# A change to a kernel

A Trainium2 kernel in raw Bass. Each change is traced through the code before it is run; then its result is given, and at the end why.

## The inputs

From the reference program:

~~~python
kernel_name = 'mk_conv_seq_d4_conv_nhwc768_r2_ee526c'
~~~

The reference program's inputs, by name, type and shape:

~~~text
x: float32 [2, 64, 64, 384]
L0_conv_w1: float32 [2, 8, 48, 48]
L0_conv_b1: float32 [2, 8, 48]
L0_conv_w2: float32 [2, 8, 48, 48]
L0_conv_b2: float32 [2, 8, 48]
L1_conv_ln1_g: float32 [384]
L1_conv_ln1_b: float32 [384]
L1_conv_ln2_g: float32 [384]
L1_conv_ln2_b: float32 [384]
L1_conv_w1: float32 [2, 8, 48, 48]
L1_conv_b1: float32 [2, 8, 48]
L1_conv_w2: float32 [2, 8, 48, 48]
L1_conv_b2: float32 [2, 8, 48]
L1_conv_mlp_w1: float32 [384, 1536]
L1_conv_mlp_b1: float32 [1536]
L1_conv_mlp_w2: float32 [1536, 384]
L1_conv_mlp_b2: float32 [384]
L2_conv_w1r: float32 [48, 48]
L2_conv_w1i: float32 [48, 48]
L2_conv_b1: float32 [48, 2]
L2_conv_w2r: float32 [48, 48]
L2_conv_w2i: float32 [48, 48]
L2_conv_b2: float32 [48, 2]
L3_conv_w1: float32 [8, 48, 48, 2]
L3_conv_b1: float32 [8, 48, 2]
L3_conv_w2: float32 [8, 48, 48, 2]
L3_conv_b2: float32 [8, 48, 2]
~~~

## The kernel

This version passes the check below. Parts that the changes do not touch are left out, as marked.

~~~python
from contextlib import ExitStack
import concourse.bass as bass
from concourse import mybir
ALU = mybir.AluOpType
ACT = mybir.ActivationFunctionType
F32 = mybir.dt.float32
F32R = mybir.dt.float32r
P = 128
BATCH, SIDE, CHANNELS = 2, 64, 384
BLOCKS, BLOCK = 8, 48
PAIR = 2 * BLOCK
PAIRS = CHANNELS // PAIR
HALF = SIDE // 2
HIDDEN = 4 * CHANNELS
KC, HC = CHANNELS // P, HIDDEN // P
# ... lines 16 to 18 left out
WPART = 2 * CHANNELS
WPARTS = KC * HIDDEN // WPART
# ... lines 21 to 25 left out
SPAN = BATCH * HALF
CHAN = 8
CHUNKS = BLOCK // CHAN
ROWCHUNK = 8
ROWCHUNKS = SIDE // ROWCHUNK
# ... lines 31 to 38 stand in the diff
MIX = SIDE + BLOCK
SECOND, BIAS = ROWS, ROWS + PAIR
W_COLS = BIAS + 1
MINUS = W_COLS
W_ALL = W_COLS + BLOCK
W_STEPS = 9
class Layer:
    def __init__(self, index, kh, forward, act, shrink, norm):
        self.index, self.kh, self.forward = index, kh, forward
        self.act, self.shrink, self.norm = act, shrink, norm
# ... lines 49 to 53 left out
        self.f1_at = [0, 1, 3, 5, 7, 8] if self.full else [0, 1, 3, 4, 6, 7]
# ... lines 55 to 59 left out
LAYER = [Layer(0, SIDE, 1.0, ACT.Relu, True, False),
# ... lines 61 to 63 left out
SEGMENTS = [(0, BLOCKS), (BLOCKS, 2 * BLOCKS), (2 * BLOCKS, 4 * BLOCKS)]
UNITS = LAYERS * PAIRS
def layer_of(g):
    return LAYER[g // BLOCKS]
# ... lines 68 to 71 left out
def buffer_of(unit):
    return unit % 3 if unit < 2 * PAIRS else (unit - 2 * PAIRS) % 3
def uses_before(unit):
    return sum(buffer_of(n) == buffer_of(unit) for n in range(unit))
# ... lines 76 to 91 left out
def build(nc, x, consts, spectral, ln1, cols, w1, w2, b2, out):
    with ExitStack() as ctx:
        def sb(name, shape):
            return ctx.enter_context(nc.sbuf_tensor(name, shape, F32))
        def sbr(name, shape):
            return ctx.enter_context(nc.sbuf_tensor(name, shape, F32R))
        def sem(name):
            return ctx.enter_context(nc.semaphore(name))
        after = [nc.dram_tensor(f"after_{n}", (BATCH, SIDE * SIDE, CHANNELS), F32).ap() for n in range(4)]
        layer_in = [x, after[0], after[2], after[3]]
        layer_out = [after[0], after[1], after[3], out]
        const = sb("const", [P, C_COLS])
        lnrow = sb("lnrow", [P, 2, CHANNELS])
        colp = sb("colp", [P, HC + 2 * KC])
        stat = sb("stat", [P, 4, 6])
        mv = sb("mv", [P, SIDE, 2])
        rstd = sb("rstd", [P, SIDE])
        mv2 = sb("mv2", [P, 2, 4, 2])
        rstd2 = sb("rstd2", [P, 2, 4])
        power = sb("power", [P, 1])
        eps = sb("eps", [P, 1])
        counts = sb("counts", [P, 4])
        d6h, d6l = sbr("d6h", [P, 2, P]), sbr("d6l", [P, 2, P])
        w1h = sbr("w1h", [P, KC * HIDDEN])
        xs = [sb("xs0", [P, SIDE, PAIR])]
        with ExitStack() as scope:
# ... lines 118 to 131 stand in the diff
            vh, vl = sb("vh", [P, SIDE, BLOCK], F32R), sb("vl", [P, SIDE, BLOCK], F32R)
            wstage = sb("wstage", [P, 2, W_COLS])
            w = [sb(f"w{n}", [P, 2, W_ALL]) for n in range(2)]
            wh = [sb(f"wh{n}", [P, 2, ROWS], F32R) for n in range(2)]
            wl = [sb(f"wl{n}", [P, 2, ROWS], F32R) for n in range(2)]
        with ExitStack() as scope:
            def sb(name, shape, dtype=F32):
                return scope.enter_context(nc.sbuf_tensor(name, shape, dtype))
            om = sb("om", [P, 2, 4, CHANNELS])
            mth = sb("mth", [P, 2, KC, TOKENS], F32R)
            with nc.sbuf_tensor("w1raw", [P, KC * HIDDEN], F32) as w1raw:
# ... lines 143 to 148 left out
            with nc.sbuf_tensor("w2raw", [P, KC * HIDDEN], F32) as w2raw:
# ... lines 150 to 154 left out
            mt = sb("mt", [P, KC, TOKENS])
            mtl = sb("mtl", [P, 2, KC, TOKENS], F32R)
            gh = sb("gh", [P, 4, TOKENS], F32R)
        ps = ctx.enter_context(nc.psum_tensor("ps", [P, 8, 512], F32))
# ... lines 159 to 165 stand in the diff
        x_first = sem("x_first")
        w_loaded, w_ready = sem("w_loaded"), sem("w_ready")
        f1_done, f2_done, m1_done, m2_done = sem("f1_done"), sem("f2_done"), sem("m1_done"), sem("m2_done")
        f5_done, f6_done = sem("f5_done"), sem("f6_done")
# ... lines 170 to 177 stand in the diff
        w2_loaded, w2_high, w2_low = sem("w2_loaded"), sem("w2_high"), sem("w2_low")
        m_loaded = [sem("m_loaded0"), sem("m_loaded1")]
        m_stored = [sem("m_stored0"), sem("m_stored1")]
        st2_done, mv2_ready, rs2_step, rstd2_ready = sem("st2_done"), sem("mv2_ready"), sem("rs2_step"), sem("rstd2_ready")
        xh_ready, skip_ready = sem("xh_ready"), sem("skip_ready")
        turned, mt_ready, mt_high, mt_low = sem("turned"), sem("mt_ready"), sem("mt_high"), sem("mt_low")
        mm1_done, g_ready, g_high, g_low = sem("mm1_done"), sem("g_ready"), sem("g_high"), sem("g_low")
        mm2_done, om_ready = sem("mm2_done"), sem("om_ready")
        def basis(col, width=P):
            return const[:, col:col + width]
# ... lines 188 to 200 stand in the diff
        @block.sync
        def _(sp):
            def load_weights(unit):
                layer, i = unit // PAIRS, unit % PAIRS
                sp.dma_start(wstage[0:MIX, :, :],
                             spectral[layer].rearrange("(g k) p n -> p g k n", k=2)[:, i]).then_inc(w_loaded, 16)
            def load_rows(unit, b, part):
                sp.dma_start(xs[buffer_of(unit)][b * SIDE:(b + 1) * SIDE, part * PART_ROWS:(part + 1) * PART_ROWS, :],
                             image(layer_in[unit // PAIRS], b, part * PART_ROWS, PART_ROWS, unit)
                             ).then_inc(x_loaded[buffer_of(unit)], 16)
# ... lines 211 to 214 left out
            def store_unit(unit):
                for part in range(PARTS):
                    sp.wait_ge(res_ready, ROWCHUNKS * (2 * unit + 1) + PART_ROWS // ROWCHUNK * (part + 1))
                    for b in range(BATCH):
                        sp.dma_start(image(layer_out[unit // PAIRS], b, part * PART_ROWS, PART_ROWS, unit),
                                     xs[buffer_of(unit)][b * SIDE:(b + 1) * SIDE,
                                                         part * PART_ROWS:(part + 1) * PART_ROWS, :]
                                     ).then_inc(stored[buffer_of(unit)], 16)
            def wait_stored(unit):
                sp.wait_ge(stored[buffer_of(unit)], LOADS * (uses_before(unit) + 1))
            def split_loads():
                for m in range(WPARTS):
                    if m:
                        sp.wait_ge(wpart_high, m)
                    sp.dma_start(wraw[:, :], w1[m // 2 * P:(m // 2 + 1) * P, m % 2 * WPART:(m % 2 + 1) * WPART]
                                 ).then_inc(wpart_loaded, 16)
            def units(first, last):
                for unit in range(first, last):
# ... lines 233 to 240 stand in the diff
                                     w2.rearrange("(k p) n -> p k n", p=P)).then_inc(w2_loaded, 16)
                    store_unit(unit)
                    if unit == 2 * PAIRS - 3:
                        wait_stored(unit)
                        sp.dma_start(w1raw[:, :].rearrange("p (k n) -> p k n", k=KC),
                                     w1.rearrange("(k p) n -> p k n", p=P)).then_inc(w1_loaded, 16)
                    elif unit + 3 < last:
                        wait_stored(unit)
                        if unit < PAIRS:
                            sp.wait_ge(st_done, SIDE * (unit + 1))
                        load_unit(unit + 3)
            def token_mlp_moves():
                wait_stored(2 * PAIRS - 2)
                wait_stored(2 * PAIRS - 1)
                for r in range(2):
                    sp.dma_start(xm[:, r], tile_view(after[1], r)).then_inc(m_loaded[r], 16)
                sp.dma_start(b2row[:, :], b2.partition_broadcast(P)).then_inc(s_wts, 16)
                def body(i, last):
                    for r in range(2):
                        if last and r == 1:
                            for n in range(2):
                                sp.wait_ge(m_stored[n], 16 * (TILES // 2 - 1))
                            for b in range(BATCH):
                                for part in range(PARTS if b == 0 else PARTS - 1):
                                    load_rows(2 * PAIRS, b, part)
                        sp.wait_ge(om_ready, 4 * (r + 1) + i * 8)
                        sp.dma_start(tile_view(after[2], 2 * i + r), om[:, r]).then_inc(m_stored[r], 16)
                        if not last:
                            sp.dma_start(xm[:, r], tile_view(after[1], 2 * i + (2 + r))).then_inc(m_loaded[r], 16)
                iterate(sp, TILES // 2, body)
# ... lines 271 to 280 stand in the diff
                             ).then_inc(x_loaded[0], 16 * PARTS)
            load_unit(1)
            sp.wait_ge(w_ready, W_STEPS)
            load_weights(1)
            load_unit(2)
# ... lines 286 to 291 stand in the diff
            load_unit(2 * PAIRS + 1)
            load_unit(2 * PAIRS + 2)
            sp.wait_ge(w_ready, W_STEPS * (2 * PAIRS + 1))
            load_weights(2 * PAIRS + 1)
            units(2 * PAIRS, 4 * PAIRS)
            for unit in range(4 * PAIRS - 3, 4 * PAIRS):
                wait_stored(unit)
        @block.tensor
        def _(pe):
            def f1(g, k):
                L = layer_of(g)
# ... lines 303 to 335 stand in the diff
                unit = g // 2
                if t == 0 and g % 2 == 0:
                    pe.wait_ge(w_ready, W_STEPS * (unit + 1))
                n = groups_before(g) + t
                pe.wait_ge(zf_low, n + 1)
                width = L.groups[t][1] * L.kh
                for m, (weight, data) in enumerate([(wh, zfh), (wh, zfl), (wl, zfh)]):
                    mm = pe.matmul(ps[0:ROWS, M1_BANK, 0:width], weight[unit % 2][0:MIX, g % 2, :],
                                   data[0:MIX, n % 2, 0:width], start=m == 0, stop=m == 2)
                mm.then_inc(m1_done, 1)
            def m2(g, t):
                L = layer_of(g)
                n = groups_before(g) + t
                pe.wait_ge(h_ready, n + 1)
                if n >= 1:
                    pe.wait_ge(u_ready, n)
                mix = w[g // 2 % 2]
                start, size = L.groups[t]
                for c in range(size):
                    for a in range(2):
                        col = SECOND + a * BLOCK if start + c < SPAN else (MINUS, SECOND)[a]
# ... lines 357 to 360 left out
            def f5(g, k):
                L = layer_of(g)
                n = CHUNKS * g + k
                if k == 0:
                    pe.wait_ge(u_ready, groups_before(g + 1))
                    if L.norm and g % BLOCKS < 2:
                        pe.wait_ge(u_clear, 2)
                if n >= 1:
                    pe.wait_ge(v_low, n)
# ... lines 370 to 376 stand in the diff
            def f6(g, k):
# ... lines 378 to 383 stand in the diff
                rows = slice(k * ROWCHUNK, (k + 1) * ROWCHUNK)
                for m, (weight, data) in enumerate([(d6h, vh), (d6h, vl), (d6l, vh)]):
                    mm = pe.matmul(ps[:, F6_BANKS[n % 2], 0:ROWCHUNK * BLOCK], weight[:, d, :],
                                   data[:, rows, :].rearrange("p h c -> p (h c)"), start=m == 0, stop=m == 2)
                mm.then_inc(f6_done, 1)
            def spectral(first, last):
                for k in range(CHUNKS):
                    f1(first, k)
                for g in range(first, last):
                    L = layer_of(g)
                    for t in range(L.n):
                        if t:
                            m1(g, t - 1)
                        elif g > first:
                            m1(g - 1, layer_of(g - 1).n - 1)
                        done, rows = rows_at(g, t)
                        if done >= first:
                            for k in rows:
                                f6(done, k)
                        f2(g, t)
                        if t in L.f1_at and g + 1 < last:
                            f1(g + 1, L.f1_at.index(t))
                        if t in L.f5_at and g > first:
                            f5(g - 1, L.f5_at.index(t))
                        if t:
                            m2(g, t - 1)
                        elif g > first:
                            m2(g - 1, layer_of(g - 1).n - 1)
                g = last - 1
                m1(g, layer_of(g).n - 1)
                for k in range(2, 5):
                    f6(g - 1, k)
                m2(g, layer_of(g).n - 1)
                for k in range(5, ROWCHUNKS):
                    f6(g - 1, k)
                for k in range(CHUNKS):
                    f5(g, k)
                for k in range(ROWCHUNKS):
                    f6(g, k)
            def turn(r, i, k):
                if k == 0:
                    pe.wait_ge(xh_ready, 4 * (r + 1) + i * 8)
                if k >= 2:
                    pe.wait_ge(mt_ready, KC * r + k - 1 + i * (2 * KC))
                for j in range(4):
                    mm = pe.transpose(ps[:, TURN_BANKS[k % 2], j * P:(j + 1) * P],
                                      xh[:, r, j, k * P:(k + 1) * P], ident)
                mm.then_inc(turned, 1)
            def token_mlp():
                def first(r, i, n):
# ... lines 434 to 439 left out
                    for k in range(KC):
                        at = slice(k * HIDDEN + n * P, k * HIDDEN + (n + 1) * P)
# ... lines 442 to 445 left out
                def second(r, i, n):
# ... lines 447 to 451 left out
                    at = slice(n * CHANNELS, (n + 1) * CHANNELS)
                    for j in range(4):
                        part = slice(j * P, (j + 1) * P)
# ... lines 455 to 459 left out
                def tile(r, i, following):
                    for t in range(HC + LAG):
                        if t < HC:
                            first(r, i, t)
                        if 0 <= t - TURN_AT < KC and following:
                            turn(*following, t - TURN_AT)
                        if t >= LAG:
                            second(r, i, t - LAG)
                def body(i, last):
                    tile(0, i, (1, i))
                    tile(1, i, None if last else (0, i + 1))
# ... lines 471 to 479 stand in the diff
            pe.wait_ge(gap_clear, 2)
            spectral(*SEGMENTS[2])
        @block.scalar
        def _(act):
# ... lines 484 to 491 stand in the diff
                act.wait_ge(f2_done, n + 1)
                width = L.groups[t][1] * L.kh
                act.activation(zfh[0:MIX, n % 2, 0:width], ps[0:MIX, F2_BANK, 0:width], ACT.Copy).then_inc(zf_high, 1)
            def m1(g, t):
                L = layer_of(g)
                n = groups_before(g) + t
                act.wait_ge(m1_done, n + 1)
                width = L.groups[t][1] * L.kh
                act.activation(h[0:ROWS, n % 2, 0:width], ps[0:ROWS, M1_BANK, 0:width],
                               L.act, bias=w[g // 2 % 2][0:ROWS, g % 2, BIAS:W_COLS]).then_inc(h_ready, 1)
            def f5(g, k):
                act.wait_ge(f5_done, CHUNKS * g + k + 1)
                act.activation(vh[:, :, k * CHAN:(k + 1) * CHAN],
                               ps[:, F5_BANK, :].rearrange("p (c h) -> p h c", h=SIDE), ACT.Copy).then_inc(v_high, 1)
            def split(m):
# ... lines 507 to 513 stand in the diff
                    for t in range(L.n):
                        if t:
                            m1(g, t - 1)
                        elif g > first:
# ... lines 518 to 527 stand in the diff
                for k in range(CHUNKS):
                    f5(g, k)
            def turn(r, i, k):
                if r == 0 and k == 0 and first_of(i):
                    act.wait_ge(s_wts, 32)
                act.wait_ge(turned, KC * r + k + 1 + i * (2 * KC))
                act.activation(mt[:, k, :], ps[:, TURN_BANKS[k % 2], :], ACT.Identity,
                               scale=colp[:, HC + k:HC + k + 1],
                               bias=colp[:, HC + KC + k:HC + KC + k + 1]).then_inc(mt_ready, 1)
            def token_mlp():
                def first(r, i, n):
                    act.wait_ge(mm1_done, HC * r + n + 1 + i * (2 * HC))
                    wait_past(act, g_low, HC * r + n - 1 + i * (2 * HC))
                    act.activation(g[:, n % 2, :], ps[:, MM1_BANKS[n % 2], :], ACT.Gelu,
                                   bias=colp[:, n:n + 1]).then_inc(g_ready, 1)
                    act.wait_ge(g_ready, HC * r + n + 1 + i * (2 * HC))
                    act.activation(gh[:, n % 4, :], g[:, n % 2, :], ACT.Copy).then_inc(g_high, 1)
# ... lines 545 to 553 left out
                for n in range(HC):
                    at = slice(n * CHANNELS, (n + 1) * CHANNELS)
                    act.activation(w2h[:, at], w2raw[:, at], ACT.Copy).then_inc(w2_high, 1)
# ... lines 557 to 564 left out
        def _(dve):
            def f2(g, t):
                L = layer_of(g)
                n = groups_before(g) + t
                dve.wait_ge(zf_high, n + 1)
                width = L.groups[t][1] * L.kh
                dve.tensor_tensor(zfl[0:MIX, n % 2, 0:width], ps[0:MIX, F2_BANK, 0:width], zfh[0:MIX, n % 2, 0:width],
                                  ALU.subtract).then_inc(zf_low, 1)
            def m2(g, t):
# ... lines 574 to 588 stand in the diff
                dve.tensor_tensor(vl[:, :, at], ps[:, F5_BANK, :].rearrange("p (c h) -> p h c", h=SIDE), vh[:, :, at],
                                  ALU.subtract).then_inc(v_low, 1)
            def f6(g, k):
                n = ROWCHUNKS * g + k
                L = layer_of(g)
                if L.norm and k == 0:
                    dve.wait_ge(sum_ready, CHUNKS * (g - BLOCKS + 1))
                dve.wait_ge(f6_done, n + 1)
                to = residual(g, k * ROWCHUNK, ROWCHUNK)
                dve.tensor_tensor(to, ps[:, F6_BANKS[n % 2], 0:ROWCHUNK * BLOCK].rearrange("p (h c) -> p h c", c=BLOCK),
# ... lines 599 to 622 stand in the diff
                    dve.wait_ge(w1_loaded, 16)
                    dve.wait_ge(wpart_high, WPARTS)
# ... lines 625 to 639 stand in the diff
                    L = layer_of(g)
                    for t in range(L.n):
                        done, rows = rows_at(g, t)
                        if done >= first:
                            for k in rows:
                                f6(done, k)
                        f2(g, t)
                        if t in L.f5_at and g > first:
                            f5(g - 1, L.f5_at.index(t))
                        if t:
                            m2(g, t - 1)
                        elif g > first:
                            m2(g - 1, layer_of(g - 1).n - 1)
                        if norm and t in L.f1_at:
                            n = CHUNKS * (g + 1 - first) + L.f1_at.index(t) + ahead
                            if n < CHUNKS * (last - first):
                                centre(n)
                        if norm and 0 <= L.n * (g - last + 2) + t - 4 < HC:
                            split_first(L.n * (g - last + 2) + t - 4)
                g = last - 1
                for k in range(2, 5):
                    f6(g - 1, k)
                m2(g, layer_of(g).n - 1)
                for k in range(5, ROWCHUNKS):
                    f6(g - 1, k)
                for k in range(CHUNKS):
                    f5(g, k)
                for k in range(ROWCHUNKS):
                    f6(g, k)
            def statistics(r, i):
# ... lines 670 to 674 left out
                for j in range(4):
                    dve.bn_aggr(mv2[:, r, j, :], stat[:, j, :]).then_inc(mv2_ready, 1)
            def normalise(r, i):
                dve.wait_ge(mv2_ready, 4 * (r + 1) + i * 8)
                dve.wait_ge(rstd2_ready, r + 1 + i * 2)
                for j in range(4):
                    dve.tensor_scalar(xh[:, r, j, :], xm[:, r, j, :], mv2[:, r, j, 0:1], rstd2[:, r, j:j + 1],
                                      ALU.subtract, ALU.mult).then_inc(xh_ready, 1)
# ... lines 683 to 688 left out
            def split_second(n):
                dve.wait_ge(w2_high, n + 1)
                at = slice(n * CHANNELS, (n + 1) * CHANNELS)
                dve.tensor_tensor(w2l[:, at], w2raw[:, at], w2h[:, at], ALU.subtract).then_inc(w2_low, 1)
            def token_mlp():
                def split_hidden(r, i, n):
                    dve.wait_ge(g_high, HC * r + n + 1 + i * (2 * HC))
                    dve.tensor_tensor(gl[:, n % 4, :], g[:, n % 2, :], gh[:, n % 4, :],
                                      ALU.subtract).then_inc(g_low, 1)
                def results(r, i):
                    dve.wait_ge(skip_ready, r + 1 + i * 2)
                    wait_past(dve, m_stored[r], i * 16)
                    for j in range(4):
                        dve.wait_ge(mm2_done, 4 * r + j + 1 + i * 8)
                        dve.tensor_tensor(om[:, r, j, :], ps[:, MM2_BANKS[j], 0:CHANNELS], xm[:, r, j, :],
                                          ALU.add).then_inc(om_ready, 1)
# ... lines 705 to 725 left out
            dve.memset(ps[HALF:SIDE, F2_BANK, :], 0.0).then_inc(gap_clear, 1)
            dve.wait_ge(s_const, 16)
            for n in range(2):
                dve.tensor_copy(d6h[:, n, :], basis(C_D6A + n * P)).then_inc(basis_high, 1)
                dve.wait_ge(basis_high, n + 1)
                dve.tensor_tensor(d6l[:, n, :], basis(C_D6A + n * P), d6h[:, n, :], ALU.subtract).then_inc(basis_low, 1)
            spectral(*SEGMENTS[0])
            spectral(*SEGMENTS[1])
            token_mlp()
            dve.wait_ge(om_ready, 4 * TILES)
            dve.memset(ps[HALF:SIDE, F2_BANK, :], 0.0).then_inc(gap_clear, 1)
            spectral(*SEGMENTS[2])
        @block.gpsimd
# ... lines 739 to 745 stand in the diff
                if unit >= 2:
                    pool.wait_ge(m2_done, groups_before(2 * unit - 2))
                n = unit % 2
                imag = SECOND + BLOCK
                src, to = wstage[0:MIX], w[n][0:MIX]
                high = wh[n][0:MIX]
                one, row = wstage[0:ROWS], w[n][0:ROWS]
                minus = const[0:MIX, C_SIGN:C_SIGN + 1].unsqueeze(1).to_broadcast([MIX, 2, BLOCK])
                pool.tensor_tensor(to[:, :, 0:BLOCK], src[:, :, 0:BLOCK], minus, ALU.mult).then_inc(w_ready, 1)
                pool.tensor_copy(to[:, :, BLOCK:ROWS], src[:, :, BLOCK:ROWS]).then_inc(w_ready, 1)
                pool.tensor_tensor(high[:, :, 0:BLOCK], src[:, :, 0:BLOCK], minus, ALU.mult).then_inc(w_ready, 1)
                pool.tensor_copy(high[:, :, BLOCK:ROWS], src[:, :, BLOCK:ROWS]).then_inc(w_ready, 1)
                real = C_SIGN + (2 if gelu else 1)
                pool.tensor_scalar(row[:, :, SECOND:imag], one[:, :, SECOND:imag], const[0:ROWS, real:real + 1], None,
                                   ALU.mult).then_inc(w_ready, 1)
                if gelu:
                    pool.tensor_scalar(row[:, :, imag:BIAS], one[:, :, imag:BIAS],
                                       const[0:ROWS, C_SIGN + 3:C_SIGN + 4], None, ALU.mult).then_inc(w_ready, 1)
                else:
                    pool.tensor_copy(row[:, :, imag:BIAS], one[:, :, imag:BIAS]).then_inc(w_ready, 1)
                pool.tensor_copy(row[:, :, BIAS:W_COLS], one[:, :, BIAS:W_COLS]).then_inc(w_ready, 1)
                pool.tensor_scalar(row[:, :, MINUS:W_ALL], one[:, :, imag:BIAS], const[0:ROWS, C_SIGN + 4:C_SIGN + 5],
# ... lines 768 to 793 stand in the diff
                    pool.tensor_tensor(rstd2[:, r, :], mv2[:, r, :, 1], eps[:, :].to_broadcast([P, 4]), ALU.add).then_inc(rs2_step, 1)
                    pool.wait_ge(rs2_step, r + 1 + i * 2)
                    pool.tensor_tensor(rstd2[:, r, :], rstd2[:, r, :], power[:, :].to_broadcast([P, 4]), ALU.pow).then_inc(rstd2_ready, 1)
                    pool.wait_ge(s_wts, 48)
                    pool.wait_ge(xh_ready, 4 * (r + 1) + i * 8)
                    pool.tensor_tensor(xm[:, r], xm[:, r], b2row[:, :].unsqueeze(1).to_broadcast([P, 4, CHANNELS]),
                                       ALU.add).then_inc(skip_ready, 1)
# ... lines 801 to 824 stand in the diff
    half = np.arange(HALF)
    col = np.stack([np.cos(f * np.outer(n, half)), -np.sin(f * np.outer(n, half))], 1)
    col[:, 1, 0] = (-1.0) ** n
    d1 = np.einsum("wak,bd->bwakd", col, np.eye(BATCH)).reshape(P, 2 * SPAN)
    inv = 2 * col.transpose(1, 2, 0)
    inv[:, 0] /= 2
    inv[1] = np.roll(inv[1], -1, 0)
    d6 = np.einsum("akw,bd->akbdw", inv, np.eye(BATCH)).reshape(P, P)
    c, s = np.cos(f * np.outer(n, n)), np.sin(f * np.outer(n, n))
    o = np.zeros((SIDE, SIDE))
    d2 = np.block([[c, -s], [s, c]])
    d2a, d2b = np.block([[c, -s], [o, o]]), np.block([[o, o], [c, -s]])
    d5 = np.block([[c, s], [-s, c]])
    d5h = np.concatenate([d5[0:HALF], d5[SIDE:SIDE + HALF], np.zeros((SIDE, P))], 0)
    sign = np.ones((P, 5))
    sign[SIDE:SIDE + BLOCK, 0] = -1
# ... lines 841 to 847 stand in the diff
    t = np.zeros((BLOCKS, MIX, W_COLS), np.float32)
    for row in range(2):
        rows = slice(row * BLOCK, (row + 1) * BLOCK)
        for to in range(2):
            t[:, row * SIDE:row * SIDE + BLOCK, to * BLOCK:(to + 1) * BLOCK] = w1[row ^ to]
            t[:, rows, SECOND + to * BLOCK:SECOND + (to + 1) * BLOCK] = w2[row ^ to]
        t[:, ONE_ROW, SECOND + row * BLOCK:SECOND + (row + 1) * BLOCK] = b2[row]
# ... lines 855 to 857 left out
def kernel(**inputs):
# ... lines 859 to 864 left out
    spectral = np.stack([
# ... lines 866 to 891 left out
~~~

## The check

Each version is built for the chip and then run in the instruction-level simulator with its race detector on. The run must end, and the outputs must be finite and agree with the reference within bounds. A version can fail by a data race, a semaphore race, a deadlock, NaN or inf, wrong values, a read of memory that it has not written, or a refusal by the build. The simulator fills memory that was never written with NaN and refuses most reads of bytes that still belong to an earlier tile. The race detector takes semaphore waits and drains, with what follows from them, as order. Queue order serves between TensorE's matmuls and transposes, except in the row-tile case below; on another engine it does not order a compute instruction's write after an earlier compute instruction's read, whatever the distance. It also counts as data races, when nothing orders them, two engines on one PSUM bank and 32-partition quadrant, reads included; two matmuls from different row tiles of one tiling mode into one bank and quadrant; and two Pool instructions in which different Q7 cores both read or both write the same 16 partitions, the cores being counted from each operand's start partition. A wait on an engine's compute instruction covers its earlier compute instructions. Most reads of SBUF or PSUM bytes last written under another tensor's name are refused, padding included.

## Change 1, to the kernel above

~~~diff
--- before.py
+++ after.py
@@ -31,8 +31,8 @@
 PARTS = 4
 PART_ROWS = SIDE // PARTS
 COLS = 8
-RING = 4
-(C_ID, C_D1, C_D2, C_D2A, C_D2B, C_D5, C_D5H, C_D6A, C_D6B) = [P * n for n in range(9)]
+RING = 3
+(C_D1, C_ID, C_D2, C_D2A, C_D2B, C_D5, C_D5H, C_D6A, C_D6B) = [P * n for n in range(9)]
 C_SIGN = 9 * P
 C_COLS = C_SIGN + 5
 ROWS = PAIR + 1
@@ -118,14 +118,12 @@
             def sb(name, shape, dtype=F32):
                 return scope.enter_context(nc.sbuf_tensor(name, shape, dtype))
             xs.extend([sb("xs1", [P, SIDE, PAIR]), sb("xs2", [P, SIDE, PAIR])])
-            with nc.sbuf_tensor("wraw", [P, WPART], F32) as wraw, \
-                    nc.sbuf_tensor("st", [P, SIDE, PAIRS, 6], F32) as st:
+            with nc.sbuf_tensor("wraw", [P, WPART], F32) as wraw:
                 pass
-            with nc.sbuf_tensor("xn", [P, RING, SIDE, CHAN], F32) as xn:
-                pass
-            sb("early", [P, WPART + SIDE * PAIRS * 6])
-            z = sb("z", [P, 2, BLOCK, SPAN])
-            u = sb("u", [P, 2, SPAN + BATCH, BLOCK])
+            st = sb("st", [P, SIDE, PAIRS, 6])
+            xn = sb("xn", [P, RING, CHAN, SIDE])
+            z = sb("z", [P, 2, SPAN, BLOCK])
+            u = sb("u", [P, 2, BLOCK, SPAN + BATCH])
             zfh, zfl = sb("zfh", [P, 2, COLS * SIDE], F32R), sb("zfl", [P, 2, COLS * SIDE], F32R)
             h = sb("h", [P, 2, COLS * SIDE])
             clamp = sb("clamp", [P, COLS * BLOCK])
@@ -159,7 +157,7 @@
         F1_BANKS, F6_BANKS = (0, 1), (6, 7)
         F2_BANK, M1_BANK, M2_BANK, F5_BANK = 2, 3, 4, 5
         TURN_BANKS, MM1_BANKS, MM2_BANKS = (6, 7), (4, 5), (0, 1, 2, 3)
-        s_const, s_wts = sem("s_const"), sem("s_wts")
+        s_first, s_const, s_wts = sem("s_first"), sem("s_const"), sem("s_wts")
         basis_high, basis_low = sem("basis_high"), sem("basis_low")
         x_loaded = [sem(f"x_loaded{n}") for n in range(3)]
         stored = [sem(f"stored{n}") for n in range(3)]
@@ -170,8 +168,8 @@
         z_ready, zf_high, zf_low, h_ready = sem("z_ready"), sem("zf_high"), sem("zf_low"), sem("h_ready")
         clamped, u_ready, v_high, v_low = sem("clamped"), sem("u_ready"), sem("v_high"), sem("v_low")
         res_ready, gap_clear, u_clear = sem("res_ready"), sem("gap_clear"), sem("u_clear")
-        centred, scaled, gained, xn_ready, sum_ready = (
-            sem("centred"), sem("scaled"), sem("gained"), sem("xn_ready"), sem("sum_ready"))
+        centred, scaled, xn_ready, sum_ready = sem("centred"), sem("scaled"), sem("xn_ready"), sem("sum_ready")
+        xt_ready = sem("xt_ready")
         st_done, mv_ready, rs_step, rstd_ready = sem("st_done"), sem("mv_ready"), sem("rs_step"), sem("rstd_ready")
         wpart_loaded, wpart_high = sem("wpart_loaded"), sem("wpart_high")
         w1_loaded, w1_low = sem("w1_loaded"), sem("w1_low")
@@ -188,13 +186,15 @@
         ident = basis(C_ID)
         LOADS = 16 * BATCH * PARTS
         TURN_AT = 8
-        NEXT_WEIGHTS = (8, 21, 33)
         def image(a, b, first, rows, unit):
             i = unit % PAIRS
             return a[b].rearrange("(h w) c -> w h c", w=SIDE)[:, first:first + rows, i * PAIR:(i + 1) * PAIR]
         def residual(g, first, rows):
             n = g % 2
             return xs[buffer_of(g // 2)][:, first:first + rows, n * BLOCK:(n + 1) * BLOCK]
+        def channels(g, k):
+            first = g % 2 * BLOCK + k * CHAN
+            return xs[buffer_of(g // 2)][:, :, first:first + CHAN].rearrange("p h c -> p c h")
         def tile_view(a, n):
             return a.rearrange("b (n j p) c -> p (b n) j c", p=P, j=4)[:, bass.ds(n, 1)].rearrange("p o j c -> p (o j) c")
         block = ctx.enter_context(nc.Block())
@@ -233,8 +233,6 @@
                     if unit + 2 < last:
                         sp.wait_ge(w_ready, W_STEPS * (unit + 2))
                         load_weights(unit + 2)
-                    if unit == 0:
-                        split_loads()
                     if unit == 2 * PAIRS - 1:
                         sp.wait_ge(f2_done, groups_before(2 * BLOCKS))
                         sp.dma_start(w2raw[:, :].rearrange("p (k n) -> p k n", k=HC),
@@ -271,10 +269,11 @@
                 for r in range(2):
                     sp.wait_ge(m_stored[r], 16 * TILES // 2)
                 load_rows(2 * PAIRS, 1, PARTS - 1)
+            sp.dma_start(const[:, 0:C_ID], consts[:, 0:C_ID]).then_inc(s_first, 16)
             for n in range(2):
                 sp.dma_start(xs[0][n * SIDE:(n + 1) * SIDE, :, 0:BLOCK], image(x, n, 0, SIDE, 0)[:, :, 0:BLOCK]
                              ).then_inc(x_first, 16)
-            sp.dma_start(const[:, :], consts).then_inc(s_const, 16)
+            sp.dma_start(const[:, C_ID:], consts[:, C_ID:]).then_inc(s_const, 16)
             load_weights(0)
             for n in range(2):
                 sp.dma_start(xs[0][n * SIDE:(n + 1) * SIDE, :, BLOCK:PAIR], image(x, n, 0, SIDE, 0)[:, :, BLOCK:PAIR]
@@ -286,6 +285,7 @@
             sp.dma_start(lnrow[:, :, :], ln1.rearrange("a c -> (a c)").partition_broadcast(P)
                          .rearrange("p (a c) -> p a c", a=2)).then_inc(s_wts, 16)
             sp.dma_start(colp[:, :], cols).then_inc(s_wts, 16)
+            split_loads()
             units(0, 2 * PAIRS)
             token_mlp_moves()
             load_weights(2 * PAIRS)
@@ -303,33 +303,28 @@
                 n = CHUNKS * g + k
                 if L.norm:
                     pe.wait_ge(xn_ready, n - CHUNKS * BLOCKS + 1)
-                elif k == 0:
-                    unit = g // 2
-                    if g == 0:
-                        pe.wait_ge(x_first, 16 * BATCH)
-                    elif g % 2 == 0 or unit == 0:
-                        pe.wait_ge(x_loaded[buffer_of(unit)], LOADS * (uses_before(unit) + 1))
+                else:
+                    pe.wait_ge(xt_ready, n + 1 - (CHUNKS * BLOCKS if L.index > 1 else 0))
                 if n >= 2:
                     pe.wait_ge(z_ready, n - 1)
                 for c in range(CHAN):
-                    if L.norm:
-                        data = xn[:, (n - CHUNKS * BLOCKS) % RING, :, c]
-                    else:
-                        data = xs[buffer_of(g // 2)][:, :, g % 2 * BLOCK + k * CHAN + c]
                     for a in range(2):
                         mm = pe.matmul(ps[a * SIDE:(a + 1) * SIDE, F1_BANKS[n % 2], c * SPAN:(c + 1) * SPAN],
-                                       data, basis(C_D1 + a * SPAN, SPAN), start=True, stop=True)
+                                       xn[:, n % RING, c, :], basis(C_D1 + a * SPAN, SPAN), start=True, stop=True)
                 mm.then_inc(f1_done, 1)
             def f2(g, t):
                 L = layer_of(g)
                 if t == 0:
                     pe.wait_ge(z_ready, CHUNKS * (g + 1))
+                    if g == 0:
+                        pe.wait_ge(s_const, 16)
+                        pe.wait_ge(gap_clear, 1)
                 start, size = L.groups[t]
                 for n in range(size):
                     slot, col = L.column(start + n)
                     for a in range(2):
                         mm = pe.matmul(ps[a * SIDE:a * SIDE + BLOCK, F2_BANK, n * L.kh:(n + 1) * L.kh],
-                                       z[:, g % 2, :, slot], basis(col + a * SIDE, L.kh), start=True, stop=True)
+                                       z[:, g % 2, slot, :], basis(col + a * SIDE, L.kh), start=True, stop=True)
                 mm.then_inc(f2_done, 1)
             def m1(g, t):
                 L = layer_of(g)
@@ -370,7 +365,7 @@
                 for c in range(CHAN):
                     for a in range(2):
                         mm = pe.matmul(ps[a * SIDE:(a + 1) * SIDE, F5_BANK, c * SIDE:(c + 1) * SIDE],
-                                       u[0:2 * L.kh, g % 2, BATCH * a:BATCH * a + SPAN, k * CHAN + c],
+                                       u[0:2 * L.kh, g % 2, k * CHAN + c, BATCH * a:BATCH * a + SPAN],
                                        const[0:2 * L.kh, (C_D5 if L.full else C_D5H) + a * SIDE:][:, 0:SIDE],
                                        start=True, stop=True)
                 mm.then_inc(f5_done, 1)
@@ -378,6 +373,8 @@
                 n = ROWCHUNKS * g + k
                 if k == 0:
                     pe.wait_ge(v_low, CHUNKS * (g + 1))
+                    if g == 0:
+                        pe.wait_ge(basis_low, 2)
                 if n >= 2:
                     pe.wait_ge(res_ready, n - 1)
                 d = 0 if g < BLOCKS else 1
@@ -471,9 +468,7 @@
                 for k in range(KC):
                     turn(0, 0, k)
                 iterate(pe, TILES // 2, body)
-            pe.wait_ge(s_const, 16)
-            pe.wait_ge(basis_low, 2)
-            pe.wait_ge(gap_clear, 1)
+            pe.wait_ge(s_first, 16)
             spectral(*SEGMENTS[0])
             spectral(*SEGMENTS[1])
             token_mlp()
@@ -484,8 +479,18 @@
             def f1(g, k):
                 n = CHUNKS * g + k
                 act.wait_ge(f1_done, n + 1)
-                act.activation(z[:, g % 2, k * CHAN:(k + 1) * CHAN, :].rearrange("p c s -> p (c s)"),
-                               ps[:, F1_BANKS[n % 2], :], ACT.Copy, scale=layer_of(g).forward).then_inc(z_ready, 1)
+                act.activation(z[:, g % 2, :, k * CHAN:(k + 1) * CHAN],
+                               ps[:, F1_BANKS[n % 2], :].rearrange("p (c s) -> p s c", s=SPAN),
+                               ACT.Copy, scale=layer_of(g).forward).then_inc(z_ready, 1)
+            def gain(n):
+                if n == 0:
+                    act.wait_ge(s_wts, 32)
+                act.wait_ge(scaled, n + 1)
+                for c in range(CHAN):
+                    data, channel = xn[:, n % RING, c, :], n * CHAN + c
+                    ins = act.activation(data, data, ACT.Identity, scale=lnrow[:, 0, channel:channel + 1],
+                                         bias=lnrow[:, 1, channel:channel + 1])
+                ins.then_inc(xn_ready, 1)
             def f2(g, t):
                 L = layer_of(g)
                 n = groups_before(g) + t
@@ -507,7 +512,14 @@
                 act.wait_ge(wpart_loaded, 16 * (m + 1))
                 act.activation(w1h[:, m * WPART:(m + 1) * WPART], wraw[:, :], ACT.Copy).then_inc(wpart_high, 1)
             def spectral(first, last):
+                norm = LAYER[first // BLOCKS].norm
+                ahead = 1
+                if norm:
+                    for n in range(ahead):
+                        gain(n)
                 for k in range(CHUNKS):
+                    if norm:
+                        gain(k + ahead)
                     f1(first, k)
                 for g in range(first, last):
                     L = layer_of(g)
@@ -518,10 +530,13 @@
                             m1(g - 1, layer_of(g - 1).n - 1)
                         f2(g, t)
                         if t in L.f1_at and g + 1 < last:
+                            n = CHUNKS * (g + 1 - first) + L.f1_at.index(t) + ahead
+                            if norm and n < CHUNKS * (last - first):
+                                gain(n)
                             f1(g + 1, L.f1_at.index(t))
                         if t in L.f5_at and g > first:
                             f5(g - 1, L.f5_at.index(t))
-                        if g == 0 and 1 <= t <= WPARTS:
+                        if g == 1 and 1 <= t <= WPARTS:
                             split(t - 1)
                 g = last - 1
                 m1(g, layer_of(g).n - 1)
@@ -574,15 +589,17 @@
                 L = layer_of(g)
                 dve.wait_ge(m2_done, groups_before(g) + t + 1)
                 start, size = L.groups[t]
-                to = u[0:2 * L.kh, g % 2, start:start + size, :].rearrange("p s c -> p (s c)")
+                to = u[0:2 * L.kh, g % 2, :, start:start + size]
                 data = ps[0:2 * L.kh, M2_BANK, 0:size * BLOCK]
+                turned = data.rearrange("p (s c) -> p c s", c=BLOCK)
                 if L.shrink:
                     part = clamp[0:2 * L.kh, 0:size * BLOCK]
                     dve.tensor_scalar(part, data, LAMBDA, -LAMBDA, ALU.min, ALU.max).then_inc(clamped, 1)
                     dve.wait_ge(clamped, shrunk_before(g) + t + 1)
-                    dve.tensor_tensor(to, data, part, ALU.subtract).then_inc(u_ready, 1)
+                    dve.tensor_tensor(to, turned, part.rearrange("p (s c) -> p c s", c=BLOCK),
+                                      ALU.subtract).then_inc(u_ready, 1)
                 else:
-                    dve.tensor_copy(to, data).then_inc(u_ready, 1)
+                    dve.tensor_copy(to, turned).then_inc(u_ready, 1)
             def f5(g, k):
                 dve.wait_ge(v_high, CHUNKS * g + k + 1)
                 at = slice(k * CHAN, (k + 1) * CHAN)
@@ -599,24 +616,30 @@
                                   to, ALU.add).then_inc(res_ready, 1)
                 if L.index == 0 and g % 2:
                     dve.wait_ge(res_ready, n + 1)
+                    if g == 1 and k == 0:
+                        dve.wait_ge(wpart_high, WPARTS)
                     for r in range(k * ROWCHUNK, (k + 1) * ROWCHUNK):
                         dve.bn_stats(st[:, r, g // 2, :], xs[buffer_of(g // 2)][:, r, :]).then_inc(st_done, 1)
+                    if g == BLOCKS - 1:
+                        dve.wait_ge(st_done, (PAIRS - 1) * SIDE + (k + 1) * ROWCHUNK)
+                        for r in range(k * ROWCHUNK, (k + 1) * ROWCHUNK):
+                            dve.bn_aggr(mv[:, r, :], st[:, r].rearrange("p a b -> p (a b)")).then_inc(mv_ready, 1)
             def centre(n):
                 g, k = BLOCKS + n // CHUNKS, n % CHUNKS
                 unit = g // 2
                 if n == 0:
                     dve.wait_ge(mv_ready, SIDE)
-                    dve.wait_ge(rstd_ready, 1)
+                    dve.wait_ge(rstd_ready, ROWCHUNKS)
+                    dve.wait_ge(f1_done, CHUNKS * BLOCKS)
                 if k == 0 and g % 2 == 0:
                     dve.wait_ge(x_loaded[buffer_of(unit)], LOADS * (uses_before(unit) + 1))
                 if n >= RING:
                     dve.wait_ge(sum_ready, n - RING + 1)
-                at = slice(g % 2 * BLOCK + k * CHAN, g % 2 * BLOCK + (k + 1) * CHAN)
                 to = xn[:, n % RING]
-                dve.tensor_tensor(to, xs[buffer_of(unit)][:, :, at],
-                                  mv[:, :, 0:1].to_broadcast([P, SIDE, CHAN]), ALU.subtract).then_inc(centred, 1)
+                mean = mv[:, :, 0].unsqueeze(1).to_broadcast([P, CHAN, SIDE])
+                dve.tensor_tensor(to, channels(g, k), mean, ALU.subtract).then_inc(centred, 1)
                 dve.wait_ge(centred, n + 1)
-                dve.tensor_tensor(to, to, rstd[:, :].unsqueeze(2).to_broadcast([P, SIDE, CHAN]),
+                dve.tensor_tensor(to, to, rstd[:, :].unsqueeze(1).to_broadcast([P, CHAN, SIDE]),
                                   ALU.mult).then_inc(scaled, 1)
             def split_first(n):
                 if n == 0:
@@ -625,15 +648,10 @@
                 low, raw, high = (a[:, :].rearrange("p (k n) -> p k n", k=KC)[:, :, n * P:(n + 1) * P]
                                   for a in (w1l, w1raw, w1h))
                 dve.tensor_tensor(low, raw, high, ALU.subtract).then_inc(w1_low, 1)
-            def aggregate():
-                dve.wait_ge(st_done, PAIRS * SIDE)
-                for r in range(SIDE):
-                    dve.bn_aggr(mv[:, r, :], st[:, r].rearrange("p a b -> p (a b)")).then_inc(mv_ready, 1)
             def spectral(first, last):
                 norm = LAYER[first // BLOCKS].norm
                 ahead = 2
                 if norm:
-                    aggregate()
                     for n in range(CHUNKS + ahead):
                         centre(n)
                 for g in range(first, last):
@@ -739,7 +757,6 @@
         def _(pool):
             pool.memset(power[:, :], -0.5).then_inc(rs_step, 1)
             pool.memset(eps[:, :], LN_EPS).then_inc(rs_step, 1)
-            pool.wait_ge(s_const, 16)
             def weights(unit):
                 gelu = LAYER[unit // PAIRS].act == ACT.Gelu
                 pool.wait_ge(w_loaded, 16 * (unit + 1))
@@ -768,26 +785,28 @@
                                    None, ALU.mult).then_inc(w_ready, 1)
                 pool.wait_ge(w_ready, W_STEPS * (unit + 1) - 1)
                 pool.tensor_tensor(wl[n][0:MIX], to[:, :, 0:ROWS], high, ALU.subtract).then_inc(w_ready, 1)
-            def gain(n):
-                channel = n * CHAN
-                data = xn[:, n % RING]
-                pool.wait_ge(scaled, n + 1)
-                pool.tensor_tensor(data, data, lnrow[:, 0:1, channel:channel + CHAN].to_broadcast([P, SIDE, CHAN]),
-                                   ALU.mult).then_inc(gained, 1)
-                pool.wait_ge(gained, n + 1)
-                pool.tensor_tensor(data, data, lnrow[:, 1:2, channel:channel + CHAN].to_broadcast([P, SIDE, CHAN]),
-                                   ALU.add).then_inc(xn_ready, 1)
+            def turn(g, k):
+                unit = g // 2
+                if k == 0:
+                    if g == 0:
+                        pool.wait_ge(x_first, 16 * BATCH)
+                    elif g % 2 == 0 or unit == 0:
+                        pool.wait_ge(x_loaded[buffer_of(unit)], LOADS * (uses_before(unit) + 1))
+                n = CHUNKS * g + k
+                if n >= RING:
+                    pool.wait_ge(f1_done, n - RING + 1)
+                pool.tensor_copy(xn[:, n % RING], channels(g, k)).then_inc(xt_ready, 1)
             def keep(n):
                 g, k = BLOCKS + n // CHUNKS, n % CHUNKS
-                at = slice(g % 2 * BLOCK + k * CHAN, g % 2 * BLOCK + (k + 1) * CHAN)
-                data = xs[buffer_of(g // 2)][:, :, at]
+                data = channels(g, k)
                 pool.wait_ge(f1_done, CHUNKS * BLOCKS + n + 1)
                 pool.tensor_tensor(data, data, xn[:, n % RING], ALU.add).then_inc(sum_ready, 1)
-            def root():
-                pool.wait_ge(mv_ready, SIDE)
-                pool.tensor_tensor(rstd[:, :], mv[:, :, 1], eps[:, :].to_broadcast([P, SIDE]), ALU.add).then_inc(rs_step, 1)
-                pool.wait_ge(rs_step, 3)
-                pool.tensor_tensor(rstd[:, :], rstd[:, :], power[:, :].to_broadcast([P, SIDE]), ALU.pow).then_inc(rstd_ready, 1)
+            def root(k):
+                at = slice(k * ROWCHUNK, (k + 1) * ROWCHUNK)
+                pool.wait_ge(mv_ready, (k + 1) * ROWCHUNK)
+                pool.tensor_tensor(rstd[:, at], mv[:, at, 1], eps[:, :].to_broadcast([P, ROWCHUNK]), ALU.add).then_inc(rs_step, 1)
+                pool.wait_ge(rs_step, 3 + k)
+                pool.tensor_tensor(rstd[:, at], rstd[:, at], power[:, :].to_broadcast([P, ROWCHUNK]), ALU.pow).then_inc(rstd_ready, 1)
             def token_mlp():
                 def root2(r, i):
                     pool.wait_ge(mv2_ready, 4 * (r + 1) + i * 8)
@@ -801,24 +820,31 @@
                 with pool.Fori(0, TILES // 2) as i:
                     root2(0, i)
                     root2(1, i)
-            for unit in range(PAIRS + 1):
-                weights(unit)
+            def spectral(first, last):
+                for g in range(first, last):
+                    for k in range(CHUNKS):
+                        if layer_of(g).norm:
+                            keep(CHUNKS * (g - first) + k)
+                        else:
+                            turn(g, k)
+                        if k == RING - 1 and g % 2 and g > first + 1 and g + 1 < 4 * BLOCKS:
+                            weights((g + 1) // 2)
+                        if k == CHUNKS - 1 and g in (0, 2 * BLOCKS):
+                            if g == 0:
+                                pool.wait_ge(s_const, 16)
+                            weights(g // 2)
+                            weights(g // 2 + 1)
+            spectral(*SEGMENTS[0])
             pool.wait_ge(f5_done, CHUNKS * BLOCKS)
             for n in range(2):
-                pool.memset(u[0:SIDE, n, SPAN:, :], 0.0).then_inc(u_clear, 1)
-            root()
-            pool.wait_ge(s_wts, 32)
-            for n in range(CHUNKS * BLOCKS + 2):
-                if n < CHUNKS * BLOCKS:
-                    gain(n)
-                if n >= 2:
-                    keep(n - 2)
-                if n in NEXT_WEIGHTS:
-                    weights(PAIRS + 1 + NEXT_WEIGHTS.index(n))
+                pool.memset(u[0:SIDE, n, :, SPAN:], 0.0).then_inc(u_clear, 1)
+            for k in range(ROWCHUNKS):
+                root(k)
+            weights(PAIRS + 1)
+            spectral(*SEGMENTS[1])
             token_mlp()
             pool.wait_ge(om_ready, 4 * TILES)
-            for unit in range(2 * PAIRS, 4 * PAIRS):
-                weights(unit)
+            spectral(*SEGMENTS[2])
 def host_constants():
     import numpy as np
     n, f = np.arange(SIDE), 2 * np.pi / SIDE
@@ -841,7 +867,7 @@
     sign[BLOCK:PAIR, 1:3] = -1
     sign[ONE_ROW, 2:4] = 1 / ONE_GELU
     sign[:, 4] = -1
-    return np.concatenate([np.eye(P), d1, d2, d2a, d2b, d5, d5h, d6 / (SIDE * SIDE), d6 / SIDE, sign],
+    return np.concatenate([d1, np.eye(P), d2, d2a, d2b, d5, d5h, d6 / (SIDE * SIDE), d6 / SIDE, sign],
                           1).astype(np.float32)
 def pack_spectral(w1, b1, w2, b2, one):
     import numpy as np
~~~

### Trace

1. Hunks in order.
 - Constants: `RING` 4→3; `C_D1` becomes column 0 and `C_ID` column 128.
 - SBUF: `early` goes; `st` and `xn` get separate slots, `wraw` shares `st`'s address; `xn`, `z`, `u` are transposed.
 - Semaphores: `s_first`, `xt_ready` added, `gained` removed; `NEXT_WEIGHTS` removed; `channels` added.
 - SP: `split_loads` moves ahead of `units`; `const` loads in two pieces.
 - PE: `f1` reads `xn` always; the waits on `s_const`, `gap_clear`, `basis_low` move to first use.
 - ACT: strided `z` write, new `gain`, `split` moves to g==1.
 - DVE: transposed `u` write, `bn_aggr` inside `f6`, new waits in `centre`.
 - Pool: `turn`, `keep`, `root(k)`, and `weights` scheduled inside `spectral`.
 - Host: constant order swapped.

2. Space. Outer: const 4628, lnrow 3072, colp 72, stat 96, mv 512, rstd 256, mv2 64, rstd2 32, power and eps 8, counts 16, d6 2048, w1h 18432, xs0 24576: 53812 B. First scope: xs1 and xs2 49152, st 6144, xn 6144, z 24576, u 25344, zf 8192, h 4096, clamp 1536, v 24576, wstage 1552, w 3872, wh and wl 3104: 158288 B. Together 212100; rounding to 32 B adds 252, giving 212352. The Trainium skill's SBUF page gives 224 − 16, about 208 KiB. It fits, by about 500 B. The second scope's inner lines are left out; its sizes are not altered, but z and u move up 3072 B relative to it, so the exact overlap of `w2raw` cannot be checked.

3. Constants in two pieces. PE `f1` uses columns 0..127 after `s_first` 16. `f2` of g==0 waits `s_const` and `gap_clear`; `f6` of g==0 waits `basis_low`; DVE waits `s_const` before d6; Pool waits it before `weights(0)`. The host concatenation puts `d1` first. Each reader is covered.

4. Ring in layer 0. Does `turn` overwrite a slot in use? `turn(n)` waits `f1_done >= n - 2`; slot n%3 was last read by f1(n−3), which makes `f1_done` n−2. PE waits `xt_ready >= n+1`. For layer 2, n=96: `xt_ready` 49, after 48 turns from layer 0, matches; `f1_done` 94 is met by layer 1. The ring is sound.

5. `split_loads` and `st`. SP blocks on `wpart_high` until ACT reaches g==1, t up to 6. By then units 0 to 2 and weights 0 and 1 are already issued, and Pool does weights 0 and 1 after turn(0,5). Group 1 needs nothing more from SP. `wraw` shares bytes with `st`; DVE's first `bn_stats` follows `wait_ge(wpart_high, WPARTS)` with WPARTS = 6. No cycle here.

6. Norm path. DVE `centre(0)` waits `f1_done` 48, so layer 0's reads of `xn` are over. `centre(3)` waits `sum_ready` 1, `keep(0)` needs `f1_done` 49, which needs `gain(0)`, issued before ACT's first f1. `gain(6)` needs centre(6), sum 4, f1 number 3, whose z waits are met by ACT's earlier f1s. The prologue moves. `gain` increments on its eighth activation, which covers the earlier seven. `root(k)`: two memsets then one step each, wait 3+k, matches; `rstd_ready` 8 is met. `mv_ready` 8 per row chunk is met by the `bn_aggr` calls in f6 of g=7.

7. Layouts. `z[:, g % 2, slot, :]` is [P,48], filled by ACT with `p (c s) -> p s c`; `u[..., c, s]` is written with the matching turned view, and f5 reads channel then span. Pool touches only SBUF. The shapes agree.

8. Pool's weight schedule. The line is `if k == RING - 1 and g % 2 and g > first + 1 and g + 1 < 4 * BLOCKS: weights((g + 1) // 2)`.
 - Segment 0, first=0: g=3→weights(2), g=5→weights(3), g=7→weights(4); 0 and 1 come at g=0.
 - Then explicit `weights(PAIRS + 1)` = weights(5).
 - Segment 1, first=8: g=11→6, g=13→7, g=15→weights(8), since 15 > 9 and 16 < 32.
 - Segment 2, first=16: g=16, k=5 → weights(8), weights(9).
 So unit 8 is prepared twice. Does the first call find its load?

9. `weights(8)` begins with `pool.wait_ge(w_loaded, 16 * (unit + 1))` = 144. SP's loads: weights 0 and 1 up front, then in `units(0, 8)` `if unit + 2 < last` gives 2..7. That is eight loads, `w_loaded` = 128. The ninth is `load_weights(2 * PAIRS)`, printed after `token_mlp_moves()`. Can SP get there without Pool?

10. `token_mlp_moves` opens with `wait_stored(2 * PAIRS - 1)`, unit 7; and SP first runs `store_unit(7)`, waiting `res_ready` for group 15. DVE's f6 of g=15, k=0 waits `sum_ready >= CHUNKS * (15 - 8 + 1)` = 48. Pool at g=15 has issued keep for k=0,1,2, n = 42, 43, 44, so `sum_ready` reaches 45. Then comes weights(8), ahead of keep(45..47) in Pool's stream. Pool waits on SP's ninth load, SP on the store of unit 7, DVE on Pool's 48th keep. The cycle closes: Pool → SP → DVE → Pool.

11. Could another increment meet 144? Only `load_weights` increments `w_loaded`. Could DVE's centre calls be an earlier stop? centre(47) waits `sum_ready` 45, which is met, so PE's f1 of g=15 completes; the stop is f6 of g=15. The same line at g=7 asks weights(4), loaded at unit 2, and stays fine.

12. Weighing. Everything before g=15 is ordered by printed waits; the unseen placement of `w2raw` is only a possibility of a race. The wait for `w_loaded` 144 cannot be met on any schedule, so the run is expected to stop near the end of layer 1, before the token MLP.

Verdict before the run: it deadlocks (chance of passing: 3 in 100).

### Result

The version deadlocked.

~~~text
DeadlockException: Deadlock detected!
simulate(): machine quiescent with 47 timeline(s) still parked — deadlock:
  core 0 I-21653: parked on SemWait { wait: SyncWait { sync_type: semaphore, id: 157, ant_name: Some("turned"), wait_mode: sem_ge_imm, wait_value: Some(1), wait_reg: None }, receive_overhead_ns: 8 }
  core 0 I-240: parked on SemWait { wait: SyncWait { sync_type: semaphore, id: 128, ant_name: Some("res_ready"), wait_mode: sem_ge_imm, wait_value: Some(122), wait_reg: None }, receive_overhead_ns: 0 }
  core 0 I-24792: parked on SemWait { wait: SyncWait { sync_type: semaphore, id: 134, ant_name: Some("sum_ready"), wait_mode: sem_ge_imm, wait_value: Some(48), wait_reg: None }, receive_overhead_ns: 11 }
  core 0 I-26960: parked on SemWait { wait: SyncWait { sync_type: semaphore, id: 112, ant_name: Some("w_loaded"), wait_mode: sem_ge_imm, wait_value: Some(144), wait_reg: None }, receive_overhead_ns: 8 }
[cut]
~~~

## Trying a fix

Step 10 found it, with steps 8 and 9: `w_loaded` 144 is Pool's `weights(8)` at g=15, `sum_ready` 48 DVE's `f6`, `res_ready` 122 SP's `store_unit(7)`. ACT's `turned` 1 is downstream; the rest is cut. Pool must skip the call at the layer 1 boundary; unit 8 is prepared at g=16.

~~~diff
--- before.py
+++ after.py
@@ -828,5 +828,5 @@
                         else:
                             turn(g, k)
-                        if k == RING - 1 and g % 2 and g > first + 1 and g + 1 < 4 * BLOCKS:
+                        if k == RING - 1 and g % 2 and g > first + 1 and g + 1 not in (2 * BLOCKS, 4 * BLOCKS):
                             weights((g + 1) // 2)
                         if k == CHUNKS - 1 and g in (0, 2 * BLOCKS):
~~~

Pool now runs keep(45) to keep(47) straight on, so `sum_ready` reaches 48. Units 0 to 15 are each prepared once: g=7 still prepares unit 4, which a test against `last` would lose, and `w_ready` counts match. No space or semaphore is added. The main risk is a race hidden so far, such as `w2raw` against the moved `xn` or `z`, whose exact overlap rests on left-out lines; a pass is likelier. Chance of passing: 73 in 100.

The patched version passed the check.

The run confirms the cure: with the boundary call skipped, the check ends and the outputs agree. The condition is mended at its source, with no wait added. Nothing real is given up, since unit 8 could not be prepared before its load. The printed trips show no second place to mend. The forecast's `w2raw` risk, a guess resting on left-out lines, did not show as a fault. The patched version was not run on a chip.

## Why change 1 failed

A blocking wait is safe only if what it waits for can be issued without any later work of the waiting engine. That follows from each engine running its stream in order. Before the change, `NEXT_WEIGHTS` prepared only units 5 to 7 in layer 1, and unit 8 followed `token_mlp()`. A chip would hang too: the Trainium skill's page on debugging hangs names unsatisfiable semaphore waits.

The trace in hindsight. The forecast before the run was right, and steps 8 to 10 decided it. One detail of step 10 is false: `token_mlp_moves` opens with `wait_stored(2 * PAIRS - 2)`, unit 6, and the wait on unit 7 comes second. SP stops before either, in `store_unit(7)`, so the cycle stands. Step 5 holds SP one trip too long: its last wait in `split_loads` is for `wpart_high` 5, which `split(4)` gives at t=5; its finding of no cycle there stands. Step 2's 32 B rounding was an assumption; the version built, so space is settled. Its doubt over `w2raw`, which rests on left-out lines and returns in step 12 as a possible race, is answered for this check: the patched version passes with the same layout.

To carry over. When preparation work is moved into the per-group loop of an engine that also feeds that loop's consumers, list the unit each trip prepares, a segment's last group included, and check that its load can be issued without this engine's later work.
